# A change to a kernel

A Trainium2 kernel in raw Bass. Each change is traced through the code before it is run; then its result is given, and at the end why.

## The inputs

From the reference program:

~~~python
kernel_name = 'mk_decoder_preln_d1_seqx_r8_9339b6'
~~~

The reference program's inputs, by name, type and shape:

~~~text
x: float32 [16, 256, 128]
ctx_768: float32 [16, 1601, 96]
L0_attn_w_q: float32 [128, 128]
L0_attn_b_q: float32 [128]
L0_attn_w_k: float32 [128, 128]
L0_attn_b_k: float32 [128]
L0_attn_w_v: float32 [128, 128]
L0_attn_b_v: float32 [128]
L0_attn_w_out: float32 [128, 128]
L0_attn_b_out: float32 [128]
L0_xattn_Wq: float32 [128, 1024]
L0_xattn_Wk: float32 [96, 1024]
L0_xattn_Wv: float32 [96, 1024]
L0_xattn_Wo: float32 [1024, 128]
L0_xattn_bo: float32 [128]
L0_ffn_attention_mask: float32 [4, 1, 512, 512]
L0_ffn_position_ids: int32 [4, 512]
L0_ffn_router_w: float32 [128, 1]
L0_ffn_router_b: float32 [1]
L0_ffn_wq: float32 [128, 128]
L0_ffn_wk: float32 [128, 128]
L0_ffn_wv: float32 [128, 128]
L0_ffn_wo: float32 [128, 128]
L0_ffn_w1: float32 [128, 512]
L0_ffn_w2: float32 [512, 128]
L0_ffn_ln1: float32 [128]
L0_ffn_ln2: float32 [128]
~~~

## The kernel

This version passes the check below. Parts that the changes do not touch are left out, as marked.

~~~python
from collections import namedtuple
from contextlib import ExitStack
import numpy as np
import concourse.bass as bass
from concourse import mybir
F32 = mybir.dt.float32
BF16 = mybir.dt.bfloat16
F16 = mybir.dt.float16
I32 = mybir.dt.int32
ALU = mybir.AluOpType
ACT = mybir.ActivationFunctionType
AX_X = mybir.AxisListType.X
AX_XY = mybir.AxisListType.XY
P = 128
B, S, D = 16, 256, 128
T = S // P
NC, DC = 1601, 96
H, DH = 16, 64
KT = 13
KP = -(-NC // KT)
KFULL = NC - (KP - 1) * KT
EVEN_ROWS = KP // 16 * 16
HP = H // 2
QD = 4
MC = H * DC // P
QC = MC // QD
W2 = 2 * S
TILES = HP * KT
TOTAL = B * TILES
LAST_PAIRS = TOTAL // 2 - 4
F = 512
FH, FD = 16, 8
CAP = S // 8
NSEL = CAP - 1
MB, MS = 4, 512
NG = B // 4
LN_EPS, RMS_EPS = 1e-5, 1e-6
ROPE_BASE = 10000.0
PRING = 10
ERING = 12
AV_LAG = 8
ROUND_LAG = 2
LO_LAG = 4
NQ = 4
NKEY = KT * KP // NQ
EARLY = 4
SA_SCALE = float(D) ** -0.5
TURN = (6.28125, 0.00193500518798828125, 3.0199159819560e-07)
MAGIC = 1.5 * 2.0 ** 23
REST = 2.0 ** -6
KEEP = 1.0 - REST
SHIFT = 6
EXPONENT = 0x7F800000
SHIFT_ROW = 4096.0
LEAST = -3.0e38
UNREAD = 32
PI = 3.1415925
Step = namedtuple("Step", "kind a i")
def self_attention(b):
    return [(k, b) for k in ("ln_stats0", "ln0", "sa_t", "sa_qk", "sa_v", "sa_s", "sa_turn", "sa_o",
                             "ln_stats1", "sa_n2", "sa_f")]
def chosen(gq):
    kinds = ((1, "c_gather"), (0, "c_rs1"), (0, "c_ra1"), (1, "c_turn"), (1, "c_qkm"), (0, "c_rope"), (1, "c_val"),
             (1, "c_tqk"), (0, "c_keys"), (1, "c_sc"), (1, "c_texp"), (0, "c_den"), (1, "c_att"), (1, "c_tatt"),
             (1, "c_po"), (0, "c_rs2"), (0, "c_ra2"), (1, "c_thid"), (1, "c_up"), (1, "c_down"))
    return [(u, (k, gq)) for u, k in kinds] + [(1, ("c_scat", gq, b4)) for b4 in range(4)]
SA_PLACES = (5, 8, 10, 12, 30, 32, 56)
SEL_PLACE = 35
TURN_PLACES = (55, 60, 62, 64)
SIGMA_PLACE = 68
CHOSEN_PLACES = (82, 83, 84, 87, 94)
LATER = {
    "act": {"c_gather": 1, "c_sc": 5, "c_tatt": 1, "c_texp": -1, "c_turn": -1, "sa_f": 1, "sa_qk": 1,
            "sa_turn": 1},
    "dve": {"c_att": -2, "c_ra2": -1, "c_rope": 2, "c_rs1": 1, "c_scat": 1, "c_thid": 2, "keys": 1,
            "ln_stats1": -2, "norm": 1, "proj": 1, "sel_rank": 1},
    "pool": {"c_rs1": 1, "c_rs2": -2, "c_turn": 4, "ln_stats0": 3, "ln_stats2": -1, "norm": 3},
}
Q_LEAD, MAX_LEAD, ROW_LEAD = 38, 35, 9
FIRST_HEADS = ((2, 4, 0, 6, 8), (4, 8, 7, 19, 20), (8, 12, 20, 40, 43), (12, 16, 43, 66, 69))
def beside_plan():
    at = {}
    for gq in range(NG - 1):
        places = iter([TILES * b + k for b in range(4 * gq + 4, 4 * gq + 8) for k in CHOSEN_PLACES])
        n = 0
        for uses_bank, step in chosen(gq):
            n = next(p for p in places if p > n) if uses_bank else n + 1
            at.setdefault(n // TILES, []).append((n % TILES, step))
    return at
def transposes_of(b):
    return [("ctx_t", b, part, t0, min(t0 + 7, KT)) for part in range(2) for t0 in (0, 7)]
def context_of(b):
    return [(k, b, x) for k in ("ctx_hi", "ctx_lo") for x in range(2)]
def spread(steps, first, last):
    return [(first + k * (last - first + 1) // len(steps), step) for k, step in enumerate(steps)]
def maximum(n, ht):
    return [("diff", n, ht), ("base", n, ht), ("fold", n, ht)]
def ahead(n):
    if n == 0:
        todo = [(max(KT * hp - Q_LEAD, 5 * hp - 5), ("q", n, hp)) for hp in range(2, HP)]
        groups = FIRST_HEADS
    else:
        todo = [(KT * hp - Q_LEAD, ("q", n, hp)) for hp in range(HP)]
        firsts = [(h, KT * h // 2) for h in range(0, H, EARLY)]
        groups = [(h, h + EARLY, k - MAX_LEAD, k - ROW_LEAD - 3, k - ROW_LEAD) for h, k in firsts]
    for h0, h1, start, end, row in groups:
# ... lines 107 to 110 left out
def plan(b, beside):
    n = b + 1
    todo = [(k, step) for k, step in ahead(b) if k >= 0]
    if b >= 1:
        after = AV_LAG + KT + 5
# ... lines 116 to 119 left out
        todo += [(9, ("ln_stats0", 1)), (12, ("ln0", 1))]
        todo += [(10 + 4 * x, ("load_x", x)) for x in range(2, B)] + [(72, ("load_rest",))]
        todo += [(10, ("ctx_max", 1)), (18, ("sigma", 1)), (22, ("ctx_scale", 1))]
    if b + 2 < B:
        todo += [(SIGMA_PLACE - 10, ("ctx_max", b + 2)), (SIGMA_PLACE, ("sigma", b + 2)),
                 (SIGMA_PLACE + 2, ("ctx_scale", b + 2))]
        todo += [(96, ("ln_stats0", b + 2)), (101, ("ln0", b + 2))]
# ... lines 127 to 137 left out
    stats, norm, turn, qk, val, sc, probs, att, stats1, norm1, x2 = self_attention(0)
# ... lines 139 to 157 left out
def whole_order(engine):
    shift = LATER.get(engine, {})
    out, stream = [], []
    def put(n, kind, *a):
        stream.append((n + shift.get(kind, 0), len(stream), (kind, *a)))
    out += opening(engine)
    groups, todo = beside_plan(), []
    for n in range(TOTAL + AV_LAG):
        b, k = n // TILES, n % TILES
        if k == 0 and b < B:
            todo = plan(b, groups)
        if k == AV_LAG + (29 if b == 0 else 12) and b + 2 < B:
            put(n, "load_ctx", b + 2)
        if n < TOTAL:
            put(n, "st", n)
        late = n - AV_LAG
        if late >= 1 and late % KT == 1:
            put(n, "av", late - 1)
        if late >= 0 and late % KT:
            put(n, "av", late)
        if n % 2 and ROUND_LAG <= n < TOTAL + ROUND_LAG:
            put(n, "round", n // 2 - ROUND_LAG // 2)
        if n % 2 and LO_LAG <= n < TOTAL + LO_LAG:
            put(n, "lo", n // 2 - LO_LAG // 2)
        while todo and todo[0][0] <= k and b < B:
            put(n, *todo.pop(0)[1])
        done = n - AV_LAG - (KT - 1)
        if done >= 2 and (done - 2) % KT == 0:
            put(n, "norm", (done - 2) // KT)
        for late, step in ((-1, ("turn_u", 0)), (1, ("turn_u", 1)), (5, ("proj",))):
            late += KT
            if done >= late and (done - late) % (2 * KT) == KT:
                quad = (done - late) // (2 * KT)
                put(n, step[0], quad // QD, quad % QD, *step[1:])
    out += [step for _, _, step in sorted(stream)]
    out += [("norm", B * HP - 1), ("turn_u", B - 1, QD - 1, 0), ("turn_u", B - 1, QD - 1, 1), ("proj", B - 1, QD - 1)]
    out += [("ln_stats2", B - 1), ("sel_w", B - 1), ("sel_row", B - 1)]
    out += [("sel_count", B - 1, 0), ("sel_count", B - 1, 1), ("sel_rank", B - 1)]
    out += [step for _, step in chosen(NG - 1)]
    seen, steps = {}, []
    for kind, *a in out:
        seen[kind] = seen.get(kind, 0) + 1
        steps.append(Step(kind, tuple(a), seen[kind]))
    return steps
SPARE = {
    "sa_t": "sa_xT", "sa_qk": "sa_k", "sa_v": "sa_vp", "sa_s": "sa_ex", "sa_turn": "sa_exT", "sa_o": "sa_x1",
    "sa_f": "x2_lo", "wvo": "crow", "ctx_t": "ct", "q": "q_lo", "placemax": "pm_hi", "turn_u": "ut", "proj": "pj_x",
    "sigma": "sg_max", "gtop": "gt_max",
    "sel_row": "sel_cnt", "c_gather": "cg_mr", "c_turn": "c_mrT", "c_qkm": "c_qk", "c_val": "c_vx", "c_tqk": "c_fqk",
    "c_sc": "c_sc0", "c_texp": "c_eT", "c_att": "c_on", "c_tatt": "c_oT", "c_po": "c_xa", "c_thid": "c_gs",
    "c_up": "c_ht", "c_down": "c_x2", "c_scat": "c_out",
}
class Waits:
    def __init__(self, eng):
        self.eng, self.seen = eng, {}
    def wait_ge(self, sem, value):
        if self.seen.get(id(sem), 0) < value:
            self.eng.wait_ge(sem, value)
            self.seen[id(sem)] = value
def build(nc, a, out):
    with ExitStack() as ctx:
        def sb(name, shape, dt=F32, until=ctx):
            return until.enter_context(nc.sbuf_tensor(name, shape, dt))
        sems = {}
        def sg(name):
            if name not in sems:
                sems[name] = ctx.enter_context(nc.semaphore(name))
            return sems[name]
        pe, act, dve, pool, sp = nc.tensor, nc.scalar, nc.vector, nc.gpsimd, nc.sync
        PS = ctx.enter_context(nc.psum_tensor("PS", [P, 8, 512], F32))
# ... lines 228 to 233 left out
        headmask = sb("headmask", [P, FH])
# ... lines 235 to 242 left out
        fwq = sb("fwq", [P, 2, P])
        fwv = sb("fwv", [P, P])
        fwo = sb("fwo", [P, P])
        fw1 = sb("fw1", [P, F])
        fw2 = sb("fw2", [P, F // P, P])
        ln1r = sb("ln1r", [P, P])
        ln2r = sb("ln2r", [P, P])
        rwr = sb("rwr", [P, P])
        rbc = sb("rbc", [P, 1])
        posi = sb("posi", [P, MB, T], I32)
        msk = sb("msk", [P, MB, T, S])
        X = sb("X", [P, B * T, D])
        XW = D + 1 + FD
        X3 = sb("X3", [P, 4, T, XW])
        GT = sb("GT", [P, 4, T, CAP])
# ... lines 258 to 269 left out
        XS = sb("XS", [P, XW])
# ... lines 271 to 273 left out
        ss = sb("ss", [P, 2])
        hn = sb("hn", [P, D])
        sq = sb("sq", [P, D])
        hnT = sb("hnT", [P, P])
        QK = sb("QK", [P, 2, FH, 2, FD // 2])
        QR = sb("QR", [P, 2, FH, 2, FD // 2])
        rt = sb("rt", [P, 2, 2 * FH, FD // 2])
        fqkT = sb("fqkT", [P, 2, P])
        VX = sb("VX", [P, 4, FH // 4, 32])
        KX = sb("KX", [P, 4, FH, CAP])
        SC = sb("SC", [P, FH, CAP])
        fmx = sb("fmx", [P, FH])
        fden = sb("fden", [P, FH])
        ON = sb("ON", [P, FH, FD])
        oT = sb("oT", [P, P])
        XA = sb("XA", [P, D])
# ... lines 290 to 292 left out
        HT = spread_keys[:, 0, :].rearrange("p (f n) -> p f n", n=P)
        eT = spread_keys[:, 1, :].rearrange("p (h q) -> p h q", q=P)
        hn4 = spread_keys[:, 2, :].rearrange("p (b r k) -> p b r k", b=4, r=4)
        GS = spread_keys[:, 3, 0:T * P].rearrange("p (t q) -> p t q", q=P)
        X2T = sb("X2T", [P, 2, 2, S], F16)
        G = sb("G", [P, 2, H, DC], F16)
        M = sb("M", [P, MC, D])
# ... lines 300 to 305 left out
        AH = sb("AH", [DC + 1, H * S], F16)
        AL = sb("AL", [DC, H * S], F16)
        KD = [sb(f"KD{i}", [DC, 2 * NKEY], F16) for i in range(2)]
# ... lines 309 to 319 left out
        U = [sb(f"U{i}", [P, 4, DC + 1]) for i in range(2)]
        Un = [sb(f"Un{i}", [P, T, 4, DC]) for i in range(2)]
        UT = sb("UT", [P, T, QC, P])
# ... lines 323 to 343 left out
        PF = sb("PF", [KP, PRING, W2])
        EH = sb("EH", [KP, ERING, W2], F16)
        EL = sb("EL", [KP, ERING, W2], F16)
# ... lines 347 to 351 left out
        rows = [slice(32 * b4, 32 * b4 + 32) for b4 in range(4)]
        GM_BANKS = ((2, 3, 6, 0), (4, 5, 2, 6))
        HEAD_BANKS = (7, 6, 0, 1)
        TAIL_BANKS = (0, 1, 2, 3, 4, 6, 7)
        LAST_TURN = ("turn_u", B - 1, QD - 1, 1)
        LAST_SUMS = B * HP - 1
        G2 = G[:, :, :, :].rearrange("p w (j e) c -> p w e j c", e=2)
        M_CHUNKS = [of for m in range(HP // 2)
                    for of in (((2 * m, 0),), ((2 * m, P), (2 * m + 1, -64)), ((2 * m + 1, 64),))]
        CONST_IDENT, CONST_TURNS, CONST_ALL = 5, 12, 28
        HALVES = (slice(0, 7), slice(7, KT))
        BUSY = {("sa_t", 0): 9, ("sa_qk", 0): 2, ("sa_o", 0): 1, ("sa_f", 0): 4, ("q", 0, 0): 4, ("diff", 0, 0): 3,
# ... lines 364 to 368 left out
                ("c_scat", NG - 1, 0): 2}
        STREAM_BUSY = {}
        for gq in range(NG - 1):
            STREAM_BUSY |= {("base", 4 * gq + 6, 7): 3, ("c_thid", gq): 3, ("c_scat", gq, 0): 2}
        BUSY_LATER = (("sa_f", 0), ("q", 0, 0), *((k, 0, ht) for k in ("diff", "base") for ht in range(4)))
        order = whole_order("pe")
        orders = {e: whole_order(e) for e in ("act", "dve", "pool")}
# ... lines 376 to 380 left out
        M_PLACED = {}
# ... lines 382 to 385 left out
        def rounded(p):
            if p >= LAST_PAIRS:
                return sg("eh_act"), p - LAST_PAIRS + LAST_PAIRS // 4 + 1
            return (sg("eh_act"), p // 4 + 1) if p % 4 == 0 else (sg("eh_dve"), p // 4 * 3 + p % 4)
        def lowered(p):
            return (sg("lo_dve"), p - LAST_PAIRS + 1) if p >= LAST_PAIRS else (sg("lo_pool"), p + 1)
        def bank_of(s):
            k = spare_place[(s.kind, *s.a)]
            if k < head_upto:
                return HEAD_BANKS[k % 4]
            if (s.kind, *s.a) == LAST_TURN:
                return 2
            return 7 if k < tail_from else TAIL_BANKS[(k - tail_from) % 7]
        def left(s):
            return sg(SPARE[s.kind]), s.i * (T if s.kind == "sel_row" else 1)
        def last_of_head(bank):
            return left([s for k, s in enumerate(spare[:head_upto]) if HEAD_BANKS[k % 4] == bank][-1])
        def freed(s):
            k = spare_place[(s.kind, *s.a)]
            if k == head_upto:
                return last_of_head(7)
            if (s.kind, *s.a) == LAST_TURN:
                return sg("relu"), len(fold_of)
            before = k - 4 if k < head_upto else k - 1 if k < tail_from else k - 7
            if before < 0 or tail_from <= k < tail_from + 6:
                return None
            if k == tail_from + 6:
                before = tail_from - 1
            return left(spare[before])
        fold_of = {s.a: s.i for s in order if s.kind == "fold"}
        def tensor_program():
            w = Waits(pe)
            def bank_free(s):
                k = spare_place[(s.kind, *s.a)]
                if tail_from <= k < tail_from + 6:
                    w.wait_ge(sg("un_last"), 1)
                    w.wait_ge(sg("relu"), len(fold_of))
                    w.wait_ge(sg("fold"), len(fold_of))
                    w.wait_ge(sg("ex"), TOTAL)
                elif freed(s):
                    w.wait_ge(*freed(s))
                return bank_of(s)
            w.wait_ge(sg("const"), CONST_IDENT)
            wide = identb[:, :].rearrange("p (o c) -> p o c", o=1).to_broadcast([P, 4, P])
            def keep_busy(*step):
                bank = 6 if step in BUSY_LATER else 5
                if step in BUSY_LATER:
                    w.wait_ge(*last_of_head(6))
                for _ in range(BUSY.get(step, 0)):
                    pe.matmul(PS[:, bank, :], identb[:, :], wide, start=True, stop=True)
            def keep_busy_until_scores(n, *step):
                w.wait_ge(sg("ex"), n - 1)
                for _ in range(STREAM_BUSY[step]):
                    pe.matmul(PS[:, 4 + n % 2, :], identb[:, :], wide, start=True, stop=True)
            scored = 0
            for s in order:
# ... lines 442 to 670 left out
                elif k == "c_turn":
                    w.wait_ge(sg("c_hn1"), i)
                    w.wait_ge(sg("cg_mr"), i)
                    kb = bank_free(s)
                    pe.transpose(PS[:, kb, 0:P], hn[:, :], ident[:, :])
                    for t in range(T):
                        m = pe.transpose(PS[:, kb, (1 + t) * P:(2 + t) * P], mrow[:, t:S:T], ident[:, :])
                    m.then_inc(sg("ctn_mm"), 1)
                elif k == "c_qkm":
                    w.wait_ge(sg("c_mrT"), i)
                    w.wait_ge(sg("in_fw"), 160)
                    kb = bank_free(s)
                    for b4 in range(4):
                        for t in range(T):
                            pe.matmul(PS[rows[b4], kb, 0:CAP], mrT[:, t, rows[b4]], GT[:, b4, t, :],
                                      start=(t == 0), stop=(t == T - 1))
                    pe.matmul(PS[:, kb, S:2 * S], hnT[:, :], fwq[:, :, :], start=True, stop=True).then_inc(sg("cq_mm"), 1)
                elif k == "c_val":
                    w.wait_ge(sg("c_hn4"), i)
                    kb = bank_free(s)
                    for b4 in range(4):
                        m = pe.matmul(PS[:, kb, b4 * P:(b4 + 1) * P], hn4[:, b4, :, :].rearrange("p r k -> p (r k)"),
                                      fwv[:, :], start=True, stop=True)
                    m.then_inc(sg("cv_mm"), 1)
                elif k == "c_tqk":
                    w.wait_ge(sg("c_rope"), i)
                    kb = bank_free(s)
                    for wh in range(2):
                        m = pe.transpose(PS[:, kb, wh * P:(wh + 1) * P],
                                         QR[:, wh, :, :, :].rearrange("p h u f -> p (h u f)"), ident[:, :])
                    m.then_inc(sg("ctq_mm"), 1)
                elif k == "c_sc":
                    kb = bank_free(s)
                    for b4 in range(4):
                        w.wait_ge(sg("c_kx"), 4 * i - 3 + b4)
                        m = pe.matmul(PS[rows[b4], kb, :], fqkT[:, 0, rows[b4]], KX[:, b4, :, :], start=True, stop=True)
                    m.then_inc(sg("csc_mm"), 1)
                elif k == "c_texp":
                    w.wait_ge(sg("c_exp"), i)
# ... lines 710 to 732 left out
                elif k == "c_thid":
# ... lines 734 to 736 left out
                    for t in range(T):
                        pe.transpose(PS[:, kb, (1 + t) * P:(2 + t) * P], GTt[:, t, :], ident[:, :])
                    pe.transpose(PS[:, kb, 0:P], hn[:, :], ident[:, :]).then_inc(sg("cth_mm"), 1)
                elif k == "c_up":
                    w.wait_ge(sg("c_hn2T"), i)
                    kb = bank_free(s)
                    for f in range(F // P):
                        m = pe.matmul(PS[:, kb, f * P:(f + 1) * P], fw1[:, f * P:(f + 1) * P], hn2T[:, :],
                                      start=True, stop=True)
# ... lines 746 to 761 left out
        def scalar_program():
# ... lines 763 to 770 left out
            for s in orders["act"]:
# ... lines 772 to 875 left out
                elif k == "gsplit":
                    q, = s.a
                    w.wait_ge(sg("g_scale"), q + 1)
                    for even in range(2):
                        g = PS[:, GM_BANKS[q][even], :].rearrange("p (h c) -> p h c", c=P)[:, :, 0:DC]
                        act.activation(G2[:, 0, even, 4 * q:4 * q + 4, :], g, ACT.Copy,
                                       scale=gkeep[:, q:q + 1]).then_inc(sg("g_hi"), 1)
                elif k == "trig":
                    w.wait_ge(sg("trig_in"), 1)
                    act.activation(trig[:, :, :, :, :], trig[:, :, :, :, :], ACT.Sin).then_inc(sg("trig"), 1)
                elif k == "c_gather":
                    w.wait_ge(sg("cg_mm"), i)
                    w.wait_ge(sg("cg_xs"), i)
                    act.activation(mrow[:, :], PS[:, bank_of(s), S:2 * S], ACT.Copy).then_inc(sg("cg_mr"), 1)
                elif k == "c_turn":
                    w.wait_ge(sg("ctn_mm"), i)
                    act.activation(hnT[:, :], PS[:, bank_of(s), 0:P], ACT.Copy).then_inc(sg("c_hnT"), 1)
                elif k == "c_qkm":
                    w.wait_ge(sg("cq_mm"), i)
                    w.wait_ge(sg("c_msel"), i)
                    act.activation(QK[:, :, :, :, :].rearrange("p w h u f -> p (w h u f)"),
                                   PS[:, bank_of(s), S:2 * S], ACT.Copy).then_inc(sg("c_qk"), 1)
                elif k == "c_tqk":
                    w.wait_ge(sg("ctq_mm"), i)
                    act.activation(fqkT[:, :, :], PS[:, bank_of(s), 0:2 * P].rearrange("p (w q) -> p w q", q=P),
                                   ACT.Copy).then_inc(sg("c_fqk"), 1)
                elif k == "c_sc":
                    w.wait_ge(sg("c_scs"), i)
                    act.activation(SC[:, :, 0:NSEL], SC[:, :, 0:NSEL], ACT.Exp).then_inc(sg("c_exp"), 1)
                elif k == "c_texp":
                    w.wait_ge(sg("cte_mm"), i)
                    act.activation(eT[:, :, :], PS[:, bank_of(s), :].rearrange("p (h q) -> p h q", q=P),
                                   ACT.Copy).then_inc(sg("c_eT"), 1)
                    if s.a[0] == NG - 1:
                        w.wait_ge(sg("const"), CONST_IDENT)
# ... lines 911 to 922 left out
        def vector_program():
# ... lines 924 to 926 left out
            def own_step():
                nonlocal own
                own += 1
                return sg("dve_step"), 1
            def own_steps():
                return sg("dve_step"), own
            spilled = 0
            def spill():
                nonlocal spilled
                spilled += 1
                return unread[:, spilled % UNREAD:spilled % UNREAD + 1]
            def normalize(which, b, dst_of, done):
                w.wait_ge(sg(f"ln_rstd{which}"), b + 1)
                for t in range(T):
                    m = dve.tensor_scalar(dst_of(t), X[:, T * b + t, :], mv[:, which, t, 0:1], None, ALU.subtract, ALU.add,
                                          accum_out=spill())
                m.then_inc(*own_step())
                w.wait_ge(*own_steps())
                for t in range(T):
                    m = dve.tensor_scalar(dst_of(t), dst_of(t), rstd[:, which, t:t + 1], None, ALU.mult, ALU.add,
                                          accum_out=spill())
                m.then_inc(sg(done), 1)
            def scale_queries(b, halves):
                j = b % 4
                w.wait_ge(sg("sigma"), b + 1)
                w.wait_ge(sg("g_scale"), halves.stop)
                dve.tensor_scalar(qscale[:, :, j, halves], gback[:, :, halves], u_scale[:, j:j + 1], None, ALU.mult, ALU.add,
                                  accum_out=spill()).then_inc(sg("q_scale"), 1)
            for s in orders["dve"]:
# ... lines 956 to 1262 left out
                elif k == "c_gather":
                    w.wait_ge(sg("cg_mm"), i)
                    dve.tensor_copy(XS[:, :], PS[:, bank_of(s), 0:XW]).then_inc(sg("cg_xs"), 1)
                elif k in ("c_rs1", "c_rs2"):
                    n = int(k[-1])
                    x = XS[:, 0:D] if n == 1 else XA[:, :]
                    w.wait_ge(sg("cg_xs" if n == 1 else "c_xa"), i)
                    dve.tensor_tensor_reduce(out=sq[:, :], in0=x, in1=x, scale=1.0, scalar=0.0, op0=ALU.mult,
                                             op1=ALU.add, accum_out=ss[:, n - 1:n]).then_inc(sg(f"c_ss{n}"), 1)
                elif k in ("c_ra1", "c_ra2"):
                    n = int(k[-1])
                    x, gain = (XS[:, 0:D], ln1r) if n == 1 else (XA[:, :], ln2r)
                    w.wait_ge(sg(f"c_rms{n}"), i)
                    w.wait_ge(sg("in_rows"), 64)
                    dve.scalar_tensor_tensor(out=hn[:, :], in0=x, scalar=ss[:, n - 1:n], in1=gain[:, :], op0=ALU.mult,
                                             op1=ALU.mult, accum_out=spill()).then_inc(sg(f"c_hn{n}"), 1)
                elif k == "c_turn":
                    w.wait_ge(sg("ctn_mm"), i)
                    w.wait_ge(sg("c_hnT"), i)
                    dve.tensor_copy(mrT[:, :, :], PS[:, bank_of(s), P:(1 + T) * P].rearrange(
                        "p (t q) -> p t q", q=P)).then_inc(sg("c_mrT"), 1)
                elif k == "c_qkm":
                    w.wait_ge(sg("cq_mm"), i)
                    dve.tensor_copy(msel[:, :], PS[:, bank_of(s), 0:CAP]).then_inc(sg("c_msel"), 1)
                elif k == "c_rope":
                    w.wait_ge(sg("c_qk"), i)
                    src = QK[:, :, :, :, :].rearrange("p w h u f -> p (w h) u f")
                    dst = QR[:, :, :, :, :].rearrange("p w h u f -> p (w h) u f")
                    c0 = D + 1
                    co, si = (XS[:, c0 + x * FD // 2:c0 + (x + 1) * FD // 2].rearrange("p (o f) -> p o f", o=1)
                              .to_broadcast([P, 2 * FH, FD // 2]) for x in range(2))
                    for half in range(2):
                        dve.tensor_tensor_reduce(out=dst[:, :, half, :], in0=src[:, :, half, :], in1=co, scale=1.0, scalar=0.0,
                                                 op0=ALU.mult, op1=ALU.add, accum_out=spill())
                    for half in range(2):
                        m = dve.tensor_tensor_reduce(out=rt[:, half, :, :], in0=src[:, :, 1 - half, :], in1=si, scale=1.0,
                                                     scalar=0.0, op0=ALU.mult, op1=ALU.add, accum_out=spill())
                    m.then_inc(*own_step())
                    w.wait_ge(*own_steps())
                    dve.tensor_tensor_reduce(out=dst[:, :, 0, :], in0=dst[:, :, 0, :], in1=rt[:, 0, :, :], scale=1.0,
                                             scalar=LEAST, op0=ALU.subtract, op1=ALU.max, accum_out=spill())
                    dve.tensor_tensor_reduce(out=dst[:, :, 1, :], in0=dst[:, :, 1, :], in1=rt[:, 1, :, :], scale=1.0,
                                             scalar=0.0, op0=ALU.add, op1=ALU.add,
                                             accum_out=spill()).then_inc(sg("c_rope"), 1)
                elif k == "c_val":
                    w.wait_ge(sg("cv_mm"), i)
                    dve.tensor_tensor(VX[:, :, :, :].rearrange("p b h n -> p (b h) n"),
                                      PS[:, bank_of(s), :].rearrange("p (b n) -> p b n", n=32),
                                      blockmask[:, :].rearrange("p (o n) -> p o n", o=1).to_broadcast([P, FH, 32]),
                                      ALU.mult).then_inc(sg("c_vx"), 1)
                elif k == "c_keys":
                    w.wait_ge(sg("c_fqk"), i)
                    for b4 in range(4):
                        dve.tensor_tensor_reduce(
                            out=KX[:, b4, :, :],
                            in0=fqkT[:, 1, rows[b4]].rearrange("p (o k) -> p o k", o=1).to_broadcast([P, FH, CAP]),
                            in1=headmask[:, :].rearrange("p (h o) -> p h o", o=1).to_broadcast([P, FH, CAP]),
                            scale=1.0, scalar=0.0, op0=ALU.mult, op1=ALU.add,
                            accum_out=spill()).then_inc(sg("c_kx"), 1)
                elif k == "c_sc":
                    w.wait_ge(sg("csc_mm"), i)
                    w.wait_ge(sg("const"), CONST_ALL)
                    dve.scalar_tensor_tensor(
                        out=SC[:, :, 0:NSEL],
                        in0=PS[:, bank_of(s), :].rearrange("p (h k) -> p h k", k=CAP)[:, :, 0:NSEL],
                        scalar=float(FD) ** -0.5,
                        in1=msel[:, 0:NSEL].rearrange("p (o k) -> p o k", o=1).to_broadcast([P, FH, NSEL]),
                        op0=ALU.mult, op1=ALU.add).then_inc(sg("c_sc0"), 1)
                    w.wait_ge(sg("c_sc0"), i)
                    dve.tensor_reduce(fmx[:, :], SC[:, :, 0:NSEL], AX_X, ALU.max).then_inc(*own_step())
                    w.wait_ge(*own_steps())
                    dve.tensor_tensor_reduce(out=SC[:, :, 0:NSEL], in0=SC[:, :, 0:NSEL],
                                             in1=fmx[:, :].rearrange("p (h o) -> p h o", o=1).to_broadcast([P, FH, NSEL]),
                                             scale=1.0, scalar=LEAST, op0=ALU.subtract, op1=ALU.max,
                                             accum_out=spill()).then_inc(sg("c_scs"), 1)
                elif k == "c_den":
                    w.wait_ge(sg("c_exp"), i)
                    dve.tensor_reduce(fden[:, :], SC[:, :, 0:NSEL], AX_X, ALU.add).then_inc(*own_step())
                    w.wait_ge(*own_steps())
                    dve.reciprocal(fden[:, :], fden[:, :]).then_inc(sg("c_den"), 1)
                elif k == "c_att":
                    w.wait_ge(sg("cat_mm"), i)
                    w.wait_ge(sg("c_den"), i)
                    dve.tensor_tensor(ON[:, :, :], PS[:, bank_of(s), 0:P].rearrange("p (n d) -> p n d", d=FD),
                                      fden[:, :].rearrange("p (h o) -> p h o", o=1).to_broadcast([P, FH, FD]),
# ... lines 1348 to 1350 left out
                    dve.tensor_tensor(XA[:, :], PS[:, bank_of(s), 0:D], XS[:, 0:D], ALU.add).then_inc(sg("c_xa"), 1)
# ... lines 1352 to 1371 left out
            def const(*made_now):
                nonlocal made
                for ins in made_now:
                    made += 1
                    ins.then_inc(sg("const"), 1)
            def const_ready():
                w.wait_ge(sg("const"), made)
            roots = 0
            def rsqrt(dst, var, n, scale, eps, done):
                nonlocal roots
                roots += 1
                pool.tensor_scalar(dst, var, scale, eps, ALU.mult, ALU.add).then_inc(sg("pool_eps"), 1)
                w.wait_ge(sg("pool_eps"), roots)
                pool.tensor_tensor(dst, dst, minus_half[:, 0:n], ALU.pow).then_inc(sg(done), 1)
# ... lines 1386 to 1468 left out
        def sync_program():
            w = Waits(sp)
            def row(name):
                return a[name].rearrange("(o n) -> o n", o=1).to_broadcast([P, a[name].shape[0]])
            def load_x(b):
                sp.dma_start(X4[:, b, :, :], x_dram[:, b, :, :]).then_inc(sg(f"in_x{min(b, 2)}"), 16)
            def load_context(b):
                c, upto = a["ctx_768"], (KP - 1) * KT
                if b >= 1:
                    w.wait_ge(sg("c_split"), 2 * b)
                whole = c[b, 0:upto, :].rearrange("(p t) d -> p t d", t=KT)
                for ps in (slice(0, EVEN_ROWS), slice(EVEN_ROWS, KP - 1)):
                    sp.dma_start(Cf[ps, :, :], whole[ps, :, :]).then_inc(sg("in_ctx"), 16)
                sp.dma_start(Cf[KP - 1:KP, 0:KFULL, :],
                             c[b, upto:NC, :].rearrange("(o t) d -> o t d", o=1)).then_inc(sg("in_ctx"), 16)
                sp.dma_start(Cf[KP - 1:KP, KFULL:KT, :],
                             c[b, NC - (KT - KFULL):NC, :].rearrange("(o t) d -> o t d", o=1)).then_inc(sg("in_ctx"), 16)
# ... lines 1486 to 1499 left out
            for js in halves:
                sp.dma_start(xWo[:, js, :], a["xWo"].rearrange("(j p) n -> p j n", p=P)[:, js, :]).then_inc(
                    sg("in_xm"), 16)
                for e in range(2):
                    sp.dma_start(wvd[DH * e:DH * e + DH, js, 64 + DC * e:64 + DC * e + DC],
                                 a["xWvT"].rearrange("(j e p) n -> e p j n", e=2, p=DH)[e, :, js, :]).then_inc(
                        sg("in_xm"), 16)
            for n, t in (("ln1", ln1r), ("ln2", ln2r)):
                sp.dma_start(t[:, :], row(n)).then_inc(sg("in_rows"), 16)
            sp.dma_start(rwr[:, :], a["router_w"].rearrange("n o -> o n").to_broadcast([P, P])).then_inc(sg("in_rows"), 16)
            sp.dma_start(rbc[:, :], row("router_b")).then_inc(sg("in_rows"), 16)
            for s in order:
                k, i = s.kind, s.i
# ... lines 1513 to 1542 left out
_NAMES = {
# ... lines 1544 to 1550 left out
_TRANSPOSED = {
# ... lines 1552 to 1554 left out
def kernel(**inputs):
# ... lines 1556 to 1559 left out
    for names, flip in ((_NAMES, False), (_TRANSPOSED, True)):
        for name, source in names.items():
# ... lines 1562 to 1564 left out
            aps[name] = nc.dram_tensor(f"in_{name}", v.shape, mybir.dt.from_np(v.dtype), kind="ExternalInput").ap()
    out = nc.dram_tensor("out_x", (B, S, D), F32, kind="ExternalOutput").ap()
# ... lines 1567 to 1570 left out
~~~

## The check

Each version is built for the chip and then run in the instruction-level simulator with its race detector on. The run must end, and the outputs must be finite and agree with the reference within bounds. A version can fail by a data race, a semaphore race, a deadlock, NaN or inf, wrong values, a read of memory that it has not written, or a refusal by the build. The simulator fills memory that was never written with NaN and refuses most reads of bytes that still belong to an earlier tile. The race detector takes semaphore waits and drains, with what follows from them, as order. Queue order serves between TensorE's matmuls and transposes, except in the row-tile case below; on another engine it does not order a compute instruction's write after an earlier compute instruction's read, whatever the distance. It also counts as data races, when nothing orders them, two engines on one PSUM bank and 32-partition quadrant, reads included; two matmuls from different row tiles of one tiling mode into one bank and quadrant; and two Pool instructions in which different Q7 cores both read or both write the same 16 partitions, the cores being counted from each operand's start partition. A wait on an engine's compute instruction covers its earlier compute instructions. Most reads of SBUF or PSUM bytes last written under another tensor's name are refused, padding included.

## Change 1, to the kernel above

~~~diff
--- before.py
+++ after.py
@@ -60,8 +60,8 @@
     return [(k, b) for k in ("ln_stats0", "ln0", "sa_t", "sa_qk", "sa_v", "sa_s", "sa_turn", "sa_o",
                              "ln_stats1", "sa_n2", "sa_f")]
 def chosen(gq):
-    kinds = ((1, "c_gather"), (0, "c_rs1"), (0, "c_ra1"), (1, "c_turn"), (1, "c_qkm"), (0, "c_rope"), (1, "c_val"),
-             (1, "c_tqk"), (0, "c_keys"), (1, "c_sc"), (1, "c_texp"), (0, "c_den"), (1, "c_att"), (1, "c_tatt"),
+    kinds = ((1, "c_gather"), (0, "c_rs1"), (0, "c_ra1"), (1, "c_turn"), (1, "c_qkm"), (1, "c_val"),
+             (1, "c_tqk"), (1, "c_sc"), (1, "c_texp"), (0, "c_den"), (1, "c_att"), (1, "c_tatt"),
              (1, "c_po"), (0, "c_rs2"), (0, "c_ra2"), (1, "c_thid"), (1, "c_up"), (1, "c_down"))
     return [(u, (k, gq)) for u, k in kinds] + [(1, ("c_scat", gq, b4)) for b4 in range(4)]
 SA_PLACES = (5, 8, 10, 12, 30, 32, 56)
@@ -69,19 +69,21 @@
 TURN_PLACES = (55, 60, 62, 64)
 SIGMA_PLACE = 68
 CHOSEN_PLACES = (82, 83, 84, 87, 94)
+FIRST_CHOSEN = 50
 LATER = {
-    "act": {"c_gather": 1, "c_sc": 5, "c_tatt": 1, "c_texp": -1, "c_turn": -1, "sa_f": 1, "sa_qk": 1,
+    "act": {"sa_f": 1, "sa_qk": 1,
             "sa_turn": 1},
-    "dve": {"c_att": -2, "c_ra2": -1, "c_rope": 2, "c_rs1": 1, "c_scat": 1, "c_thid": 2, "keys": 1,
+    "dve": {"keys": 1,
             "ln_stats1": -2, "norm": 1, "proj": 1, "sel_rank": 1},
-    "pool": {"c_rs1": 1, "c_rs2": -2, "c_turn": 4, "ln_stats0": 3, "ln_stats2": -1, "norm": 3},
+    "pool": {"ln_stats0": 3, "ln_stats2": -1, "norm": 3},
 }
 Q_LEAD, MAX_LEAD, ROW_LEAD = 38, 35, 9
 FIRST_HEADS = ((2, 4, 0, 6, 8), (4, 8, 7, 19, 20), (8, 12, 20, 40, 43), (12, 16, 43, 66, 69))
 def beside_plan():
     at = {}
     for gq in range(NG - 1):
-        places = iter([TILES * b + k for b in range(4 * gq + 4, 4 * gq + 8) for k in CHOSEN_PLACES])
+        places = iter([TILES * b + k for b in range(4 * gq + 4, 4 * gq + 8) for k in CHOSEN_PLACES
+                       if TILES * b + k > TILES * (4 * gq + 4) + FIRST_CHOSEN])
         n = 0
         for uses_bank, step in chosen(gq):
             n = next(p for p in places if p > n) if uses_bank else n + 1
@@ -120,6 +122,8 @@
         todo += [(9, ("ln_stats0", 1)), (12, ("ln0", 1))]
         todo += [(10 + 4 * x, ("load_x", x)) for x in range(2, B)] + [(72, ("load_rest",))]
         todo += [(10, ("ctx_max", 1)), (18, ("sigma", 1)), (22, ("ctx_scale", 1))]
+    if b == 1:
+        todo += [(90, ("gains",))]
     if b + 2 < B:
         todo += [(SIGMA_PLACE - 10, ("ctx_max", b + 2)), (SIGMA_PLACE, ("sigma", b + 2)),
                  (SIGMA_PLACE + 2, ("ctx_scale", b + 2))]
@@ -203,8 +207,8 @@
     "sa_t": "sa_xT", "sa_qk": "sa_k", "sa_v": "sa_vp", "sa_s": "sa_ex", "sa_turn": "sa_exT", "sa_o": "sa_x1",
     "sa_f": "x2_lo", "wvo": "crow", "ctx_t": "ct", "q": "q_lo", "placemax": "pm_hi", "turn_u": "ut", "proj": "pj_x",
     "sigma": "sg_max", "gtop": "gt_max",
-    "sel_row": "sel_cnt", "c_gather": "cg_mr", "c_turn": "c_mrT", "c_qkm": "c_qk", "c_val": "c_vx", "c_tqk": "c_fqk",
-    "c_sc": "c_sc0", "c_texp": "c_eT", "c_att": "c_on", "c_tatt": "c_oT", "c_po": "c_xa", "c_thid": "c_gs",
+    "sel_row": "sel_cnt", "c_gather": "cg_mr", "c_turn": "c_mrT", "c_qkm": "c_rope", "c_val": "c_vx", "c_tqk": "c_kx",
+    "c_sc": "c_scs", "c_texp": "c_eT", "c_att": "c_on", "c_tatt": "c_oT", "c_po": "c_xa", "c_thid": "c_gs",
     "c_up": "c_ht", "c_down": "c_x2", "c_scat": "c_out",
 }
 class Waits:
@@ -245,8 +249,7 @@
         fwo = sb("fwo", [P, P])
         fw1 = sb("fw1", [P, F])
         fw2 = sb("fw2", [P, F // P, P])
-        ln1r = sb("ln1r", [P, P])
-        ln2r = sb("ln2r", [P, P])
+        gains = sb("gains", [P, 2])
         rwr = sb("rwr", [P, P])
         rbc = sb("rbc", [P, 1])
         posi = sb("posi", [P, MB, T], I32)
@@ -275,10 +278,8 @@
         hn = sb("hn", [P, D])
         sq = sb("sq", [P, D])
         hnT = sb("hnT", [P, P])
-        QK = sb("QK", [P, 2, FH, 2, FD // 2])
         QR = sb("QR", [P, 2, FH, 2, FD // 2])
-        rt = sb("rt", [P, 2, 2 * FH, FD // 2])
-        fqkT = sb("fqkT", [P, 2, P])
+        fqT = sb("fqT", [P, P])
         VX = sb("VX", [P, 4, FH // 4, 32])
         KX = sb("KX", [P, 4, FH, CAP])
         SC = sb("SC", [P, FH, CAP])
@@ -369,7 +370,7 @@
                 ("c_scat", NG - 1, 0): 2}
         STREAM_BUSY = {}
         for gq in range(NG - 1):
-            STREAM_BUSY |= {("base", 4 * gq + 6, 7): 3, ("c_thid", gq): 3, ("c_scat", gq, 0): 2}
+            STREAM_BUSY |= {}
         BUSY_LATER = (("sa_f", 0), ("q", 0, 0), *((k, 0, ht) for k in ("diff", "base") for ht in range(4)))
         order = whole_order("pe")
         orders = {e: whole_order(e) for e in ("act", "dve", "pool")}
@@ -397,7 +398,7 @@
                 return 2
             return 7 if k < tail_from else TAIL_BANKS[(k - tail_from) % 7]
         def left(s):
-            return sg(SPARE[s.kind]), s.i * (T if s.kind == "sel_row" else 1)
+            return sg(SPARE[s.kind]), s.i * {"sel_row": T, "c_tqk": 4}.get(s.kind, 1)
         def last_of_head(bank):
             return left([s for k, s in enumerate(spare[:head_upto]) if HEAD_BANKS[k % 4] == bank][-1])
         def freed(s):
@@ -678,7 +679,7 @@
                     m.then_inc(sg("ctn_mm"), 1)
                 elif k == "c_qkm":
                     w.wait_ge(sg("c_mrT"), i)
-                    w.wait_ge(sg("in_fw"), 160)
+                    w.wait_ge(sg("gained"), 1)
                     kb = bank_free(s)
                     for b4 in range(4):
                         for t in range(T):
@@ -687,6 +688,7 @@
                     pe.matmul(PS[:, kb, S:2 * S], hnT[:, :], fwq[:, :, :], start=True, stop=True).then_inc(sg("cq_mm"), 1)
                 elif k == "c_val":
                     w.wait_ge(sg("c_hn4"), i)
+                    w.wait_ge(sg("gained"), 1)
                     kb = bank_free(s)
                     for b4 in range(4):
                         m = pe.matmul(PS[:, kb, b4 * P:(b4 + 1) * P], hn4[:, b4, :, :].rearrange("p r k -> p (r k)"),
@@ -703,7 +705,7 @@
                     kb = bank_free(s)
                     for b4 in range(4):
                         w.wait_ge(sg("c_kx"), 4 * i - 3 + b4)
-                        m = pe.matmul(PS[rows[b4], kb, :], fqkT[:, 0, rows[b4]], KX[:, b4, :, :], start=True, stop=True)
+                        m = pe.matmul(PS[rows[b4], kb, :], fqT[:, rows[b4]], KX[:, b4, :, :], start=True, stop=True)
                     m.then_inc(sg("csc_mm"), 1)
                 elif k == "c_texp":
                     w.wait_ge(sg("c_exp"), i)
@@ -739,6 +741,7 @@
                     pe.transpose(PS[:, kb, 0:P], hn[:, :], ident[:, :]).then_inc(sg("cth_mm"), 1)
                 elif k == "c_up":
                     w.wait_ge(sg("c_hn2T"), i)
+                    w.wait_ge(sg("gained"), 1)
                     kb = bank_free(s)
                     for f in range(F // P):
                         m = pe.matmul(PS[:, kb, f * P:(f + 1) * P], fw1[:, f * P:(f + 1) * P], hn2T[:, :],
@@ -883,6 +886,12 @@
                 elif k == "trig":
                     w.wait_ge(sg("trig_in"), 1)
                     act.activation(trig[:, :, :, :, :], trig[:, :, :, :, :], ACT.Sin).then_inc(sg("trig"), 1)
+                elif k == "gains":
+                    w.wait_ge(sg("in_fw"), 160)
+                    w.wait_ge(sg("in_rows"), 64)
+                    act.activation(fwq[:, :, :], fwq[:, :, :], ACT.Copy, scale=gains[:, 0:1])
+                    act.activation(fwv[:, :], fwv[:, :], ACT.Copy, scale=gains[:, 0:1])
+                    act.activation(fw1[:, :], fw1[:, :], ACT.Copy, scale=gains[:, 1:2]).then_inc(sg("gained"), 1)
                 elif k == "c_gather":
                     w.wait_ge(sg("cg_mm"), i)
                     w.wait_ge(sg("cg_xs"), i)
@@ -890,15 +899,9 @@
                 elif k == "c_turn":
                     w.wait_ge(sg("ctn_mm"), i)
                     act.activation(hnT[:, :], PS[:, bank_of(s), 0:P], ACT.Copy).then_inc(sg("c_hnT"), 1)
-                elif k == "c_qkm":
-                    w.wait_ge(sg("cq_mm"), i)
-                    w.wait_ge(sg("c_msel"), i)
-                    act.activation(QK[:, :, :, :, :].rearrange("p w h u f -> p (w h u f)"),
-                                   PS[:, bank_of(s), S:2 * S], ACT.Copy).then_inc(sg("c_qk"), 1)
                 elif k == "c_tqk":
                     w.wait_ge(sg("ctq_mm"), i)
-                    act.activation(fqkT[:, :, :], PS[:, bank_of(s), 0:2 * P].rearrange("p (w q) -> p w q", q=P),
-                                   ACT.Copy).then_inc(sg("c_fqk"), 1)
+                    act.activation(fqT[:, :], PS[:, bank_of(s), 0:P], ACT.Copy).then_inc(sg("c_fqT"), 1)
                 elif k == "c_sc":
                     w.wait_ge(sg("c_scs"), i)
                     act.activation(SC[:, :, 0:NSEL], SC[:, :, 0:NSEL], ACT.Exp).then_inc(sg("c_exp"), 1)
@@ -1271,11 +1274,10 @@
                                              op1=ALU.add, accum_out=ss[:, n - 1:n]).then_inc(sg(f"c_ss{n}"), 1)
                 elif k in ("c_ra1", "c_ra2"):
                     n = int(k[-1])
-                    x, gain = (XS[:, 0:D], ln1r) if n == 1 else (XA[:, :], ln2r)
+                    x = XS[:, 0:D] if n == 1 else XA[:, :]
                     w.wait_ge(sg(f"c_rms{n}"), i)
-                    w.wait_ge(sg("in_rows"), 64)
-                    dve.scalar_tensor_tensor(out=hn[:, :], in0=x, scalar=ss[:, n - 1:n], in1=gain[:, :], op0=ALU.mult,
-                                             op1=ALU.mult, accum_out=spill()).then_inc(sg(f"c_hn{n}"), 1)
+                    dve.tensor_scalar(hn[:, :], x, ss[:, n - 1:n], None, ALU.mult, ALU.add,
+                                      accum_out=spill()).then_inc(sg(f"c_hn{n}"), 1)
                 elif k == "c_turn":
                     w.wait_ge(sg("ctn_mm"), i)
                     w.wait_ge(sg("c_hnT"), i)
@@ -1284,57 +1286,49 @@
                 elif k == "c_qkm":
                     w.wait_ge(sg("cq_mm"), i)
                     dve.tensor_copy(msel[:, :], PS[:, bank_of(s), 0:CAP]).then_inc(sg("c_msel"), 1)
-                elif k == "c_rope":
-                    w.wait_ge(sg("c_qk"), i)
-                    src = QK[:, :, :, :, :].rearrange("p w h u f -> p (w h) u f")
+                    src = PS[:, bank_of(s), S:2 * S].rearrange("p (n u f) -> p n u f", u=2, f=FD // 2)
                     dst = QR[:, :, :, :, :].rearrange("p w h u f -> p (w h) u f")
+                    rt = PS[:, bank_of(s), 0:S].rearrange("p (u n f) -> p u n f", u=2, f=FD // 2)
                     c0 = D + 1
                     co, si = (XS[:, c0 + x * FD // 2:c0 + (x + 1) * FD // 2].rearrange("p (o f) -> p o f", o=1)
                               .to_broadcast([P, 2 * FH, FD // 2]) for x in range(2))
-                    for half in range(2):
-                        dve.tensor_tensor_reduce(out=dst[:, :, half, :], in0=src[:, :, half, :], in1=co, scale=1.0, scalar=0.0,
-                                                 op0=ALU.mult, op1=ALU.add, accum_out=spill())
-                    for half in range(2):
-                        m = dve.tensor_tensor_reduce(out=rt[:, half, :, :], in0=src[:, :, 1 - half, :], in1=si, scale=1.0,
-                                                     scalar=0.0, op0=ALU.mult, op1=ALU.add, accum_out=spill())
-                    m.then_inc(*own_step())
-                    w.wait_ge(*own_steps())
-                    dve.tensor_tensor_reduce(out=dst[:, :, 0, :], in0=dst[:, :, 0, :], in1=rt[:, 0, :, :], scale=1.0,
-                                             scalar=LEAST, op0=ALU.subtract, op1=ALU.max, accum_out=spill())
-                    dve.tensor_tensor_reduce(out=dst[:, :, 1, :], in0=dst[:, :, 1, :], in1=rt[:, 1, :, :], scale=1.0,
-                                             scalar=0.0, op0=ALU.add, op1=ALU.add,
-                                             accum_out=spill()).then_inc(sg("c_rope"), 1)
+                    w.wait_ge(sg("c_msel"), i)
+                    dve.tensor_tensor(dst[:, :, 0, :], src[:, :, 0, :], co, ALU.mult)
+                    dve.tensor_tensor(dst[:, :, 1, :], src[:, :, 1, :], co, ALU.mult)
+                    dve.tensor_tensor(rt[:, 0, :, :], src[:, :, 1, :], si, ALU.mult)
+                    dve.tensor_tensor(rt[:, 1, :, :], src[:, :, 0, :], si, ALU.mult).then_inc(*own_step())
+                    w.wait_ge(*own_steps())
+                    dve.tensor_tensor(dst[:, :, 0, :], dst[:, :, 0, :], rt[:, 0, :, :], ALU.subtract)
+                    dve.tensor_tensor(dst[:, :, 1, :], dst[:, :, 1, :], rt[:, 1, :, :], ALU.add).then_inc(sg("c_rope"), 1)
                 elif k == "c_val":
                     w.wait_ge(sg("cv_mm"), i)
                     dve.tensor_tensor(VX[:, :, :, :].rearrange("p b h n -> p (b h) n"),
                                       PS[:, bank_of(s), :].rearrange("p (b n) -> p b n", n=32),
                                       blockmask[:, :].rearrange("p (o n) -> p o n", o=1).to_broadcast([P, FH, 32]),
                                       ALU.mult).then_inc(sg("c_vx"), 1)
-                elif k == "c_keys":
-                    w.wait_ge(sg("c_fqk"), i)
+                elif k == "c_tqk":
+                    w.wait_ge(sg("ctq_mm"), i)
+                    w.wait_ge(sg("c_fqT"), i)
                     for b4 in range(4):
-                        dve.tensor_tensor_reduce(
-                            out=KX[:, b4, :, :],
-                            in0=fqkT[:, 1, rows[b4]].rearrange("p (o k) -> p o k", o=1).to_broadcast([P, FH, CAP]),
-                            in1=headmask[:, :].rearrange("p (h o) -> p h o", o=1).to_broadcast([P, FH, CAP]),
-                            scale=1.0, scalar=0.0, op0=ALU.mult, op1=ALU.add,
-                            accum_out=spill()).then_inc(sg("c_kx"), 1)
+                        keys = PS[:, bank_of(s), P + 32 * b4:P + 32 * b4 + 32]
+                        dve.tensor_tensor(KX[:, b4, :, :],
+                                          keys.rearrange("p (o k) -> p o k", o=1).to_broadcast([P, FH, CAP]),
+                                          headmask[:, :].rearrange("p (h o) -> p h o", o=1).to_broadcast([P, FH, CAP]),
+                                          ALU.mult).then_inc(sg("c_kx"), 1)
                 elif k == "c_sc":
                     w.wait_ge(sg("csc_mm"), i)
                     w.wait_ge(sg("const"), CONST_ALL)
+                    scores = PS[:, bank_of(s), :].rearrange("p (h k) -> p h k", k=CAP)[:, :, 0:NSEL]
                     dve.scalar_tensor_tensor(
-                        out=SC[:, :, 0:NSEL],
-                        in0=PS[:, bank_of(s), :].rearrange("p (h k) -> p h k", k=CAP)[:, :, 0:NSEL],
-                        scalar=float(FD) ** -0.5,
+                        out=scores, in0=scores, scalar=float(FD) ** -0.5,
                         in1=msel[:, 0:NSEL].rearrange("p (o k) -> p o k", o=1).to_broadcast([P, FH, NSEL]),
-                        op0=ALU.mult, op1=ALU.add).then_inc(sg("c_sc0"), 1)
-                    w.wait_ge(sg("c_sc0"), i)
-                    dve.tensor_reduce(fmx[:, :], SC[:, :, 0:NSEL], AX_X, ALU.max).then_inc(*own_step())
-                    w.wait_ge(*own_steps())
-                    dve.tensor_tensor_reduce(out=SC[:, :, 0:NSEL], in0=SC[:, :, 0:NSEL],
-                                             in1=fmx[:, :].rearrange("p (h o) -> p h o", o=1).to_broadcast([P, FH, NSEL]),
-                                             scale=1.0, scalar=LEAST, op0=ALU.subtract, op1=ALU.max,
-                                             accum_out=spill()).then_inc(sg("c_scs"), 1)
+                        op0=ALU.mult, op1=ALU.add).then_inc(*own_step())
+                    w.wait_ge(*own_steps())
+                    dve.tensor_reduce(fmx[:, :], scores, AX_X, ALU.max).then_inc(*own_step())
+                    w.wait_ge(*own_steps())
+                    dve.tensor_tensor(SC[:, :, 0:NSEL], scores,
+                                      fmx[:, :].rearrange("p (h o) -> p h o", o=1).to_broadcast([P, FH, NSEL]),
+                                      ALU.subtract).then_inc(sg("c_scs"), 1)
                 elif k == "c_den":
                     w.wait_ge(sg("c_exp"), i)
                     dve.tensor_reduce(fden[:, :], SC[:, :, 0:NSEL], AX_X, ALU.add).then_inc(*own_step())
@@ -1504,8 +1498,8 @@
                     sp.dma_start(wvd[DH * e:DH * e + DH, js, 64 + DC * e:64 + DC * e + DC],
                                  a["xWvT"].rearrange("(j e p) n -> e p j n", e=2, p=DH)[e, :, js, :]).then_inc(
                         sg("in_xm"), 16)
-            for n, t in (("ln1", ln1r), ("ln2", ln2r)):
-                sp.dma_start(t[:, :], row(n)).then_inc(sg("in_rows"), 16)
+            for j, n in enumerate(("ln1", "ln2")):
+                sp.dma_start(gains[:, j:j + 1], a[n].rearrange("(p o) -> p o", o=1)).then_inc(sg("in_rows"), 16)
             sp.dma_start(rwr[:, :], a["router_w"].rearrange("n o -> o n").to_broadcast([P, P])).then_inc(sg("in_rows"), 16)
             sp.dma_start(rbc[:, :], row("router_b")).then_inc(sg("in_rows"), 16)
             for s in order:
~~~

### Trace

1. Hunks, in order.
 - `chosen`: `c_rope` and `c_keys` stop being steps.
 - `FIRST_CHOSEN` filter on places; most chosen shifts leave `LATER`.
 - `plan`: new step `gains` at b = 1, place 90.
 - `SPARE`: `c_qkm` is left by `c_rope`, `c_tqk` by `c_kx` (times 4 in `left`), `c_sc` by `c_scs`.
 - Buffers: `gains [P,2]` replaces `ln1r`/`ln2r`; `QK`, `rt` and `fqkT` go; `fqT [P,P]` is new.
 - `STREAM_BUSY` becomes empty.
 - PE: `gained` waits in `c_qkm`, `c_val`, `c_up`; `c_sc` reads `fqT`.
 - ACT: `gains` scales `fwq`, `fwv`, `fw1` in place; `c_qkm` copy removed; `c_tqk` copies queries only.
 - DVE: `c_ra*` without gain; rope inside `c_qkm` with `rt` in PSUM; key expansion inside `c_tqk`; `c_sc` in place in PSUM.
 - SP: two column loads into `gains`.

2. Do the places still suffice? TILES = 8*13 = 104. The smallest chosen place is 82 > 50, so the filter drops nothing: 4*5 = 20 places. For gq = 0: `c_gather` 82, `c_rs1` 83, `c_ra1` 84, `c_turn` 87, `c_qkm` 94. Next batch: `c_val` 82, `c_tqk` 83, `c_sc` 84, `c_texp` 87, `c_den` 88, `c_att` 94. Third: `c_tatt` 82, `c_po` 83, `c_rs2` 84, `c_ra2` 85, `c_thid` 87, `c_up` 94. Fourth: `c_down` 82, scatters 83, 84, 87, 94. The last place is used exactly, so `next` never runs dry.

3. Can the removed shifts make a cycle? Every engine now takes the chosen steps in one order. Steps still shifted are the risk, among them DVE `proj` +1 and `norm` +1, pool `norm` +3. `proj` falls at k = 25, 51, 77, 103; `turn_u` at 19, 21, 45, 47, 71, 73, 97, 99. None equals 82, 83, 84, 87 or 94, so no chosen step precedes on DVE the release of a bank its PE half waits for. `norm` falls at 87 and goes to 88 on DVE; the earlier DVE `c_turn`, unshifted at 87, already stood before it with the same PE predecessors, so `c_thid` at 87 meets the same dependencies.

4. Pool `c_turn` moves from 91 to 87, ahead of pool `norm` at 90. Would PE's work up to `c_turn` need that `norm`? GpSimd cannot read PSUM by the Trainium skill's PSUM page, so pool's norm can only follow a copy out made by another engine, and DVE's part comes at 88, after DVE's own `c_turn` at 87, which waits for PE's. PE up to 87 therefore cannot need it through DVE. The pool body is left out; nothing printed forms a cycle.

5. `gains`: who writes it? SP's two loads and the `rwr`, `rbc` loads give 4*16 = 64 on `in_rows`; ACT waits 64, and `in_fw` 160, the count PE used before. `a[n].rearrange("(p o) -> p o", o=1)` gives [128,1], matching the destination. The three Copies use a [P,1] scale as `gsplit` does; the last increments `gained`, and a wait on it covers the earlier two. When `in_fw` completes lies in left-out SP code; `load_rest` at b = 0, place 72 precedes 104+90 = 194.

6. Is the scale on the right axis? `c_qkm` contracts `hnT` (partition = model dim) with `fwq` on the same partition; `c_val` and `c_up` likewise with `fwv` and `fw1`. `ln1` belongs to the first two, `ln2` to `fw1`: (x*r*g)W = (x*r)(gW). The residual uses `XS`/`XA`, untouched. Scaling runs once, before the first chosen step at n = 498. PE's removed `in_fw` wait is covered through `gained`, which also covers the other fw tensors.

7. `c_qkm` on DVE. Columns 0:32 hold `msel`, 256:512 hold q and k. `rt` takes 0:256 as [2,32,4]. Does `rt` overwrite the mask while the copy reads it? `w.wait_ge(sg("c_msel"), i)` closes that. Each product has one PSUM input (`src`), the other is `XS` in SBUF, so the skill's limit of one PSUM tensor input holds; fp32 output meets the 4-byte write rule. `src` and `rt` columns are disjoint.

8. The second pair reads `dst` and `rt`. The fourth product carries `own_step`, and the wait covers the three before it. `dst` is SBUF and `rt` PSUM: one PSUM input again. Signs: dst0 = x0 cos - x1 sin, dst1 = x1 cos + x0 sin, as before. `c_rope` rises once per group and covers both results; PE's `c_tqk` waits on it.

9. Bank release: in the stream bank 7 passes along the spare list. After `c_qkm`, PE's `c_val` waits `c_rope` i, after the last read of `rt`. ACT no longer touches this bank, so its removed `c_msel` wait has nothing to order. The removed ACT wait on `cq_mm` also guarded `hnT`; the next `c_turn` on ACT waits `ctn_mm`, a later PE instruction, which covers that matmul.

10. `c_tqk`: ACT reads columns 0:128, DVE reads 128:256 of the same bank. DVE waits `ctq_mm` and then `c_fqT`, so no collision. DVE multiplies PSUM keys with SBUF `headmask`, and 4 increments of `c_kx` give 4i; `left` returns 4i for `c_tqk`. PE `c_sc` reads `fqT` after `c_kx`, which followed `c_fqT`. `KX` and `fqT` of the previous group were read by `c_sc`: DVE has waited `csc_mm`, and ACT `c_scs` after it. Closed.

11. `c_sc`: `scores` is [P,16,31] of the bank, updated in place from one PSUM input and `msel`. An `own_step` wait precedes the reduce, another precedes the subtraction. `c_scs` then frees the bank. `SC` is overwritten after PE's transposes of it, as DVE waited `cat_mm` in the earlier `c_att`; `c_scs` also feeds ACT's Exp. Dropping the max with LEAST changes nothing.

12. `c_ra*`: `tensor_scalar` with a [P,1] scalar and an accumulator has the form `normalize` uses. `ss` is ready by `c_rms`. `hn` for n = 2 follows DVE's `ctn_mm` wait. The removed `in_rows` wait served only the gain rows here; the first `rwr` and `rbc` users run earlier, in left-out code.

13. `STREAM_BUSY` empty: `STREAM_BUSY[step]` would fail if called for any step, but it held only nine keys before, so its unseen caller must already test membership. The dummy writes to bank 4 vanish along with their `ex` wait, which only ordered those writes. Tail: banks skip 5, and seven places back the same `left` values apply.

14. Weighing: no fault is found. The riskiest access is `rt` written into the mask's PSUM columns, closed by the `c_msel` wait before it and `c_rope` after it. Remaining doubt lies in pool and SP order in left-out lines. The forecast is a pass.

Verdict before the run: it passes the check (chance of passing: 83 in 100).

### Result

The version passed the check. It also gave the right result on a Trainium2 chip.

## Why change 1 passed

A near version deadlocked:

~~~text
DeadlockException: Deadlock detected!
simulate(): machine quiescent with 7 timeline(s) still parked — deadlock:
  Core 0: ACT waits for PE, PE waits for ACT.
  Core 0: ACT is stuck at I-29867 (Activation, kernel.py:908): cte_mm (Sem182) is 0 and must be >= 1. PE I-9852 (Matmult, kernel.py:712) would add 1, but comes 4 instructions after I-9848, where PE is stuck; 3 more instructions would add to it.
  Core 0: PE is stuck at I-9848 (EventSemaphore, just before kernel.py:712): c_exp (Sem180) is 0 and must be >= 1. ACT I-29877 (Activation, kernel.py:905) would add 1, but comes 6 instructions after I-29867, where ACT is stuck; 3 more instructions would add to it.
[cut]
~~~

From that version to this one:

~~~diff
--- before.py
+++ after.py
@@ -70,10 +70,11 @@
 SIGMA_PLACE = 68
 CHOSEN_PLACES = (82, 83, 84, 87, 94)
+FIRST_CHOSEN = 50
 LATER = {
-    "act": {"c_gather": 1, "c_sc": 5, "c_tatt": 1, "c_texp": -1, "c_turn": -1, "sa_f": 1, "sa_qk": 1,
+    "act": {"sa_f": 1, "sa_qk": 1,
             "sa_turn": 1},
-    "dve": {"c_att": -2, "c_ra2": -1, "c_rope": 2, "c_rs1": 1, "c_scat": 1, "c_thid": 2, "keys": 1,
+    "dve": {"keys": 1,
             "ln_stats1": -2, "norm": 1, "proj": 1, "sel_rank": 1},
-    "pool": {"c_rs1": 1, "c_rs2": -2, "c_turn": 4, "ln_stats0": 3, "ln_stats2": -1, "norm": 3},
+    "pool": {"ln_stats0": 3, "ln_stats2": -1, "norm": 3},
 }
 Q_LEAD, MAX_LEAD, ROW_LEAD = 38, 35, 9
@@ -82,5 +83,6 @@
     at = {}
     for gq in range(NG - 1):
-        places = iter([TILES * b + k for b in range(4 * gq + 4, 4 * gq + 8) for k in CHOSEN_PLACES])
+        places = iter([TILES * b + k for b in range(4 * gq + 4, 4 * gq + 8) for k in CHOSEN_PLACES
+                       if TILES * b + k > TILES * (4 * gq + 4) + FIRST_CHOSEN])
         n = 0
         for uses_bank, step in chosen(gq):
@@ -369,5 +371,5 @@
         STREAM_BUSY = {}
         for gq in range(NG - 1):
-            STREAM_BUSY |= {("base", 4 * gq + 6, 7): 3, ("c_thid", gq): 3, ("c_scat", gq, 0): 2}
+            STREAM_BUSY |= {}
         BUSY_LATER = (("sa_f", 0), ("q", 0, 0), *((k, 0, ht) for k in ("diff", "base") for ht in range(4)))
         order = whole_order("pe")
~~~

The easiest place to break is the order in which ACT takes `c_sc` and `c_texp`. Removing `c_keys` from `chosen` moves the steps from `c_sc` to `c_ra2` to earlier places; removing `c_rope` moves none. For the first group `c_sc` went from 87 to 84 and `c_texp` from 94 to 87.

The near version kept ACT's old shifts, `"c_sc": 5` and `"c_texp": -1`. Before the change they gave 92 and 93, in the right order. With the new places they give 89 and 86, so ACT reaches `c_texp` first. There it waits `w.wait_ge(sg("cte_mm"), i)`. PE raises that only after its own `w.wait_ge(sg("c_exp"), i)`, and `c_exp` comes from ACT's `c_sc`, behind the blocked instruction.

The message names exactly this: ACT at I-29867 with `cte_mm` 0, PE at I-9848 with `c_exp` 0, whose producer I-29877 comes 6 instructions later on ACT. Both semaphores are 0, so it is the first group.

This version's act table is `{"sa_f": 1, "sa_qk": 1, "sa_turn": 1}`, so ACT keeps 84 before 87. The rule is from the code: one in-order stream per engine, sorted by place plus shift.

The place filter drops nothing, since 82 exceeds 50, and the emptied `STREAM_BUSY` removes only dummy matmuls and the `ex` wait before them.

The trace in hindsight. The forecast was right. Steps 2 and 3 decided it: the places 84 and 87 for `c_sc` and `c_texp` are correct, and "Every engine now takes the chosen steps in one order" is the fact that holds. The trace never applied the old ACT shifts to those places, so the inversion to 89 and 86 went unseen. Step 1 is wrong in "most chosen shifts leave `LATER`": all of them leave, and step 3 rests on that.

Step 9 is false in "PE's `c_val` waits `c_rope` i": between the head and the tail a spare step waits on the spare step just before it, and `turn_u` stands at 97 and 99 between `c_qkm` at 94 and `c_val` at 82 of the next batch. `c_val` follows that release only through the chain.

Steps 4, 5, 12 and 13 leaned on left-out lines. The pass settles those doubts for this version, and the chip run agrees.

To carry over. When steps are removed from a list whose places are dealt out in turn, recompute place plus shift for every engine's remaining entries in `LATER`, and check that each producer, such as ACT's `c_sc`, still precedes the step that waits on its result through another engine, such as ACT's `c_texp`.
